# Mamba block with gated linear unit and a routed mixture-of-experts layer

A Trainium2 kernel in raw Bass, and a series of changes to it. Each change is traced through the code, then its result is given.

The kernel handles 32 sequences in turns of 16 scan steps; while one sequence is scanned, the next is prepared and the one before it is finished. Each engine has its own queue: tensor for matmuls and transposes, scalar for PSUM reads and activations, vector for scans, convolutions and routing, pool for inverse standard deviations, step sizes and indirect DMA, and sync for plain DMA. Constants such as `T_AT` and `CONV_SLOTS` fix at which step, and where within it, each piece of work enters a queue. Counting semaphores order the queues; `prep_full` and `prep_read` count 15 uses of `prbank` per sequence, and `post_full` and `post_read` count 12 uses of `pobank`. A last phase gathers tokens for 64 experts, runs each expert and scatters the results by accumulating DMA.

## The inputs

The reference program's inputs, by name, type and shape:

~~~text
L0_attn_x: float32 [32, 512, 256]
L0_attn_ln_g: float32 [256]
L0_attn_ln_b: float32 [256]
L0_attn_in_proj_w: float32 [1024, 256]
L0_attn_conv_w: float32 [512, 1, 4]
L0_attn_conv_b: float32 [512]
L0_attn_x_proj_w: float32 [48, 512]
L0_attn_dt_proj_w: float32 [512, 16]
L0_attn_dt_proj_b: float32 [512]
L0_attn_A_log: float32 [512, 16]
L0_attn_D: float32 [512]
L0_attn_out_proj_w: float32 [256, 512]
L0_attn_glu_w: float32 [512, 256]
L0_attn_glu_b: float32 [512]
L0_ffn_gate_w: float32 [256, 64]
L0_ffn_shared_gate_w: float32 [256, 1]
L0_ffn_shared_gate_up_w: float32 [256, 1024]
L0_ffn_shared_down_w: float32 [512, 256]
L0_ffn_expert_gate_up_w: float32 [64, 256, 256]
L0_ffn_expert_down_w: float32 [64, 128, 256]
~~~

## The kernel

This version passes the check below. Parts that the changes do not touch are left out, as marked.

~~~python
from contextlib import ExitStack
import concourse.bass as bass
from concourse import mybir
F32 = mybir.dt.float32
BF16 = mybir.dt.bfloat16
I32 = mybir.dt.int32
ACT = mybir.ActivationFunctionType
ALU = mybir.AluOpType
AX = mybir.AxisListType
P = 128
B, L, DM = 32, 512, 256
T = B * L
NT = L // P
FM = DM // P
DI = 2 * DM
J = DI // P
N = 16
R = 16
TAPS = 4
PAD = TAPS - 1
E, CAP, TOPK = 64, 128, 8
IS = 512
KS = IS // P
IE = 128
ROW = DM + E
TILES = T // P
EPS = 1e-5
HR = 4
PREP_T, PREP_X, PREP_Z, PREP_S, PREP_D, PREP_USES = 0, 2, 6, 10, 11, 15
(POST_M, POST_G, POST_V, POST_MT, POST_XT, POST_R, POST_SG,
 POST_SG2, POST_C, POST_SU, POST_SU2, POST_DN, POST_USES) = range(13)
def mamba_moe(nc, x, vectors, in_wT, conv_w, x_wT, dt_wT, a_log, out_wT, glu_wT, router_w, sgu_w, sdown_w, egu_w, edown_w, out, counts, table, ends):
    ctx = ExitStack()
    with ctx:
        def sb(name, shape, dt=F32):
            return ctx.enter_context(nc.sbuf_tensor(name, shape, dt))
        def sem(name):
            return ctx.enter_context(nc.semaphore(name))
# ... lines 39 to 62 left out
        c_all = sb("c_all", [P, 2, L])
        xin = sb("xin", [P, NT, DM])
        xn = sb("xn", [P, NT, DM])
        xnT = sb("xnT", [P, FM, L])
        xpad = sb("xpad", [P, J, PAD + L])
# ... lines 68 to 89 left out
        ab = xpad[:, :, PAD:PAD + L]
        sg = xn[:, :, :].rearrange("p a b -> p (a b)").rearrange("p (f l) -> p f l", f=FM)
        x2T, x1 = mT, xn
        outb = mT[:, :, :].rearrange("p f l -> p (f l)")
        negmax, esum, rsum, s8, eg, gate_s = (small[:, i, :] for i in range(6))
        tau, first, loc = (dt[0][:, 0, i * E:(i + 1) * E] for i in range(3))
        idx_tile = dt[0][:, 1, 0:E].bitcast(I32)
        ER = 4
        IR = 8
# ... lines 99 to 103 left out
        def pieces(buffer, start, count, width):
            whole = buffer[:, :, :].rearrange("p j l -> p (j l)")
            return [whole[:, start + i * width:start + (i + 1) * width] for i in range(count)]
# ... lines 107 to 115 left out
        ps = ctx.enter_context(nc.psum_tensor("ps", [P, 8, L], F32))
# ... lines 117 to 136 left out
        dt_ready = sem("dt_ready")
        x_summed, xs_ready = sem("x_summed"), sem("xs_ready")
        b_full, b_copied = sem("b_full"), sem("b_copied")
        c_full, c_copied = sem("c_full"), sem("c_copied")
# ... lines 141 to 176 left out
        def wait(eng, s, value):
            if not (isinstance(value, int) and value <= 0):
                eng.wait_ge(s, value)
        def wait_apart(eng, s, value):
            eng.wait_ge(s, value)
            if not isinstance(value, int):
                eng.sem_inc(passed, 1)
        @block.sync
        def _(sp):
            def load_x(b):
                sp.wait_ge(xs_ready, 16 * b)
                sp.dma_start(xin[:, :, :], at(x_v, b)).then_inc(x_loaded, 16)
            sp.dma_start(xin[:, :, :], x_v[0]).then_inc(x_loaded, 16)
            sp.wait_ge(cleared, 6)
            for dst, src in (
# ... lines 192 to 207 left out
            def at(v, q):
                return v[q] if isinstance(q, int) else v[bass.ds(q, 1)].squeeze(0)
# ... lines 210 to 226 left out
            def store_out(q):
                sp.wait_ge(post_read, q * POST_USES + POST_USES)
                sp.dma_start(at(out_v, q), outb.rearrange("p (i d) -> p i d", i=NT)).then_inc(out_stored, 16)
            def keep_x(p, h):
                sp.wait_ge(x_summed, p + 1)
                if not (isinstance(p, int) and p < 2):
                    sp.wait_ge(post_read, (p - 2) * POST_USES + POST_MT + 1)
                sp.dma_start(xs[h][:, :, :], xin[:, :, :]).then_inc(xs_ready, 16)
            keep_x(0, 0)
            load_x(1)
# ... lines 237 to 248 left out
            def weights(e, r):
                wait(sp, e_o, e - ER + 1)
                a, d = (egu_w[e], edown_w[e]) if isinstance(e, int) else (
                    egu_w[bass.ds(e, 1)].squeeze(0), edown_w[bass.ds(e, 1)].squeeze(0))
                sp.dma_start(ewg[r], a.rearrange("(f p) n -> p f n", p=P)).then_inc(e_weights[r], 16)
                sp.dma_start(ewd[r], d).then_inc(e_weights[r], 16)
# ... lines 255 to 266 left out
        def _(pool):
# ... lines 268 to 298 left out
            def scales(s, which, k):
                wait_apart(pool, s, 3 * k + 2)
                pool.tensor_scalar(rstd[:, which, :].unsqueeze(2), mv[:, which, :, 1:2], EPS, None, ALU.add)\
                    .then_inc(rstd_ready[which], 1)
                pool.wait_ge(rstd_ready[which], 2 * k + 1)
                pool.tensor_tensor(rstd[:, which, :], rstd[:, which, :], minus_half[:, :], ALU.pow)\
                    .then_inc(rstd_ready[which], 1)
            def add_norm(p):
                pool.wait_ge(ln0, 3 * p + 3)
                pool.tensor_tensor(xin[:, :, :], xin[:, :, :], xn[:, :, :], ALU.add).then_inc(x_summed, 1)
            def split_bc(p, h):
                wait_apart(pool, prep_read, PREP_USES * p + PREP_S + 1)
# ... lines 311 to 319 left out
            def step_sizes(p, h):
                pool.wait_ge(soft, 2 * p + 2)
                pool.tensor_tensor(dt[h][:, :, :], dt[h][:, :, :], ab, ALU.add).then_inc(dt_ready, 1)
            def step_inputs(p, h):
                pool.wait_ge(dt_ready, 2 * p + 1)
                pool.tensor_tensor(dtu[h][:, :, :], dt[h][:, :, :], xc[:, :, :], ALU.mult).then_inc(dt_ready, 1)
            def turn(b, h, prep, post, finish):
                for n in range(N):
                    if prep and n == 0:
                        scales(ln0, 0, b + 1)
                    if prep and n == 2:
                        add_norm(b + 1)
                        scales(ln1, 1, b + 1)
                    if post and n == LN2_SLOT:
                        scales(ln2, 2, b - 1)
                    if n < N - 2:
# ... lines 336 to 357 left out
            def gather_tile(e, r):
                wait_apart(pool, tile_ready, e + 1)
                pool.indirect_dma_start(out=tile_counts[r], out_offset=None, in_=tiles,
                                        in_offset=bass.IndirectOffsetOnAxis(ap=ring_tile[r], axis=0))\
                    .then_inc(t_gathered[r], 16)
# ... lines 363 to 367 left out
            def gather(e, r):
                pool.wait_ge(ring_ready, e + 1)
                if not (isinstance(e, int) and e < ER):
                    wait_apart(pool, e_res, e - ER + 1)
                pool.indirect_dma_start(out=got[r % ER], out_offset=None, in_=table,
                                        in_offset=bass.IndirectOffsetOnAxis(ap=ring_in[r], axis=0))\
                    .then_inc(e_gathered[r % ER], 16)
            def scatter(e, r):
                pool.wait_ge(e_res, e + 1)
                if not (isinstance(e, int) and e == 0):
                    wait_apart(pool, e_scattered, e * 16)
                pool.indirect_dma_start(out=out, out_offset=bass.IndirectOffsetOnAxis(ap=ring_out[r], axis=0),
                                        in_=res_e[r % ER], in_offset=None, compute_op=ALU.add).then_inc(e_scattered, 16)
            def expert(e, k):
                if not (isinstance(e, int) and e + AHEAD >= E):
                    gather(e + AHEAD, (k + AHEAD) % IR)
                scatter(e, k)
                if not (isinstance(e, int) and e + TILE_AHEAD >= E):
                    gather_tile(e + TILE_AHEAD, (k + TILE_AHEAD) % IR)
# ... lines 387 to 399 left out
        def _(act):
            act.wait_ge(loaded, 16 * LOADS)
            act.activation(neg_a[:, :, :], neg_a[:, :, :], ACT.Exp).then_inc(made, 1)
            def copy_b(g, n):
                act.wait_ge(b_full, g + 1)
                wait(act, input_ready, g - 1)
                act.copy(b_all[:, n % 2, :], bcbank).then_inc(b_copied, 1)
            def copy_c(g, n):
                act.wait_ge(c_full, g + 1)
                wait(act, readout_ready, g - 1)
                act.copy(c_all[:, n % 2, :], bcbank).then_inc(c_copied, 1)
# ... lines 411 to 420 left out
            def read_xnT(p, f):
                act.wait_ge(prep_full, p * PREP_USES + PREP_T + f + 1)
                act.activation(xnT[:, f, :], prbank, ACT.Identity, bias=b_sb[:, f:f + 1],
                               scale=g_sb[:, f:f + 1]).then_inc(prep_read, 1)
            def read_xp(p, j):
                act.wait_ge(prep_full, p * PREP_USES + PREP_X + j + 1)
                wait(act, dt_ready, 2 * p)
                act.copy(xpad[:, j, PAD:PAD + L], prbank).then_inc(prep_read, 1)
            def read_z(p, h, j):
                act.wait_ge(prep_full, p * PREP_USES + PREP_Z + j + 1)
                wait(act, post_full, (p - 2) * POST_USES + POST_M + 1)
                act.copy(sz[h][:, j, :], prbank).then_inc(prep_read, 1)
            def silus(p, h):
                act.wait_ge(prep_read, p * PREP_USES + PREP_Z + J)
                act.wait_ge(conv_step, (p + 1) * J * TAPS)
                act.activation(xc[:, :, :], xc[:, :, :], ACT.Silu).then_inc(xc_ready, 1)
                act.activation(sz[h][:, :, :], sz[h][:, :, :], ACT.Silu).then_inc(z_ready, 1)
            def read_xd(p):
                act.wait_ge(prep_full, p * PREP_USES + PREP_S + 1)
                wait(act, split, 4 * p)
                act.copy(xd[:, :], prbank).then_inc(prep_read, 1)
            def read_dt(p, h, j):
                act.wait_ge(prep_full, p * PREP_USES + PREP_D + j + 1)
                wait(act, state_ready, (p - 1) * N)
                act.activation(ab[:, j, :], prbank, ACT.Abs, bias=db_sb[:, j:j + 1])
                act.activation(dt[h][:, j, :], prbank, ACT.Relu, bias=db_sb[:, j:j + 1]).then_inc(prep_read, 1)
            def soft_exp(p):
                act.wait_ge(prep_read, p * PREP_USES + PREP_USES)
                act.activation(ab, ab, ACT.Exp, scale=-1.0).then_inc(soft, 1)
            def soft_log(p):
                act.wait_ge(soft, 2 * p + 1)
                act.activation(ab, ab, ACT.Ln, bias=1.0).then_inc(soft, 1)
            def gelu(q):
                act.wait_ge(post_full, q * POST_USES + POST_M + 1)
                wait(act, out_stored, 16 * q)
                act.activation(mT[:, :, :], pobank, ACT.Gelu).then_inc(post_read, 1)
            def glu_gate(q):
                wait(act, post_read, q * POST_USES)
                act.wait_ge(post_full, q * POST_USES + POST_G + 1)
                for f in range(FM):
                    i = act.activation(sg[:, f, :], pobank[:, f, :], ACT.Sigmoid, bias=gb_sb[:, FM + f:FM + f + 1])
                i.then_inc(post_read, 1)
            def read_x2T(q):
                act.wait_ge(post_full, q * POST_USES + POST_XT + 1)
                act.copy(x2T[:, :, :], pobank).then_inc(post_read, 1)
            def router_exp(q):
                act.wait_ge(route, q * ROUTES + 2)
                for i in range(NT):
                    act.activation(pr[:, i, :], lg[:, i, 0:E], ACT.Exp, bias=negmax[:, i:i + 1],
                                   accum_out=esum[:, i:i + 1])
                act.activation(eg.unsqueeze(2), lg[:, :, E:E + 1], ACT.Exp, scale=-1.0).then_inc(exp_ready, 1)
# ... lines 472 to 479 left out
            def read_gates(q, k):
                act.wait_ge(post_full, q * POST_USES + (POST_SG, POST_SG2)[k] + 1)
                act.copy(hid[:, 2 * k:2 * k + 2, :], pobank).then_inc(post_read, 1)
            def hid_silu(q):
                act.wait_ge(post_read, q * POST_USES + POST_SG2 + 1)
                act.activation(hid[:, :, :], hid[:, :, :], ACT.Silu).then_inc(hid_ready, 1)
            def prep_at(p, h, at):
                for f in range(FM):
                    if at == T_AT[f]:
                        read_xnT(p, f)
                for j in range(J):
                    if at == X_AT[j]:
                        read_xp(p, j)
                    if at == Z_AT[j]:
# ... lines 494 to 498 left out
                if at == PX_AT[1]:
                    read_xd(p)
                if at == SOFT_AT[0]:
                    soft_exp(p)
                if at == SOFT_AT[1]:
                    soft_log(p)
            def post_at(q, h, at):
                if at == M_AT[3]:
                    gelu(q)
                if at == G_AT[1]:
                    glu_gate(q)
                if at == XT_AT:
                    read_x2T(q)
                if at == EXP_AT:
                    router_exp(q)
                if at == SG_AT[1]:
                    read_gates(q, 0)
                if at == C_AT:
                    read_counts(q, h)
                if at == SG_AT[3]:
                    read_gates(q, 1)
                if at == HID_AT:
# ... lines 521 to 523 left out
                def others(at):
                    if prep:
                        prep_at(p, 1 - h, at)
                    if post:
                        post_at(q, 1 - h, at)
# ... lines 529 to 556 left out
            def copy_rows(e, r):
                act.wait_ge(e_t, e + 1)
                wait(act, e_gu, e - 1)
                act.copy(geT[r % 2], ps[:, r % 2, 0:DM].rearrange("p (f n) -> p f n", f=FM)).then_inc(e_tc, 1)
            def gate(e, r):
                act.wait_ge(e_gu, e + 1)
                wait(act, e_hid, e - 1)
                act.activation(act_e[r % 2], ps[:, 2 + r % 2, 0:IE], ACT.Silu).then_inc(e_act, 1)
# ... lines 565 to 577 left out
        def _(pe):
            def one_row(h, row):
                return pe.matmul(bcbank, onehot[:, row:row + 1].broadcast_to([P, P]), parts[h][:, :],
                                 start=True, stop=True)
            def broadcast_b(g, h, n):
                wait(pe, c_copied, g - 1 if not isinstance(g, int) or g > 2 else g)
                if isinstance(g, int) and g == 3:
                    pe.wait_ge(b_copied, 3)
                one_row(h, n).then_inc(b_full, 1)
            def broadcast_c(g, h, n):
                last = isinstance(g, int) and g == B * N - 1
                pe.wait_ge(b_copied, g + 1 if last else g + 2)
                if last:
                    pe.wait_ge(c_copied, g)
                one_row(h, N + n).then_inc(c_full, 1)
            def start_y(b):
                pe.wait_ge(xc_ready, b + 1)
                wait(pe, y_read, b)
                for j in range(J):
                    pe.matmul(ybank[:, j, :], d_diag[:, j, :], xc[:, j, :], start=True, stop=False)
            def sum_states(g, n, j):
                if j == 0:
                    pe.wait_ge(readout_ready, g + 1)
                i = pe.matmul(ybank[:, j, :], ident[:, :], hs[:, n % HR, j, :], start=False, stop=(n == N - 1))
                if j == J - 1:
                    i.then_inc(summed, 1)
            def use_prep(p, u):
                wait(pe, prep_read, p * PREP_USES + u)
            def turn_xn(p, f):
                pe.wait_ge(ln1, 3 * p + 3)
                use_prep(p, PREP_T + f)
                for i in range(NT):
                    m = pe.transpose(prbank[:, i * P:(i + 1) * P], xn[:, i, f * P:(f + 1) * P], ident[:, :])
                m.then_inc(prep_full, 1)
            def project_in(p, u, col):
# ... lines 613 to 626 left out
            def project_dt(p, j):
                if j == 0:
                    pe.wait_ge(prep_read, p * PREP_USES + PREP_S + 1)
                use_prep(p, PREP_D + j)
                pe.matmul(prbank, w_dt[:, j * P:(j + 1) * P], xd[0:2 * R, :], start=True, stop=True)\
                    .then_inc(prep_full, 1)
            def use_post(q, u):
                wait(pe, post_read, q * POST_USES + u)
# ... lines 635 to 653 left out
            def turn_m(q):
                use_post(q, POST_MT)
                for i in range(NT):
                    for f in range(FM):
                        m = pe.transpose(po_tok[:, i, f * P:(f + 1) * P], sg[:, f, i * P:(i + 1) * P], ident[:, :])
                m.then_inc(post_full, 1)
# ... lines 660 to 671 left out
                                      start=(f == 0), stop=(f == FM - 1))
                m.then_inc(post_full, 1)
            def count(q):
                pe.wait_ge(route, q * ROUTES + MASK_STEP)
                use_post(q, POST_C)
                for i in range(NT):
                    at = (NT - 1 - i) * P
                    m = pe.matmul(pobank[0:E, 0, :], maskb[:, i, :], steps_tri[:, at:at + L],
                                  start=(i == 0), stop=(i == NT - 1))
                m.then_inc(post_full, 1)
            def shared_up(q, u, block, k):
                if k == 0:
                    use_post(q, u)
                for f in range(FM):
                    m = pe.matmul(pobank[:, k, :], w_sgu[:, f, block * P:(block + 1) * P], x2T[:, f, :],
                                  start=(f == 0), stop=(f == FM - 1))
                if k == 1:
                    m.then_inc(post_full, 1)
            def shared_down(q, i):
                if i == 0:
                    use_post(q, POST_DN)
                for k in range(KS):
                    m = pe.matmul(po_tok[:, i, :], hid[:, k, i * P:(i + 1) * P], w_sd[:, k, :],
                                  start=(k == 0), stop=(k == KS - 1))
                if i == NT - 1:
                    m.then_inc(post_full, 1)
            def prep_at(p, at):
                for f in range(FM):
                    if at == T_AT[f]:
                        turn_xn(p, f)
                for j in range(J):
                    if at == X_AT[j]:
                        project_in(p, PREP_X + j, j)
                    if at == Z_AT[j]:
                        project_in(p, PREP_Z + j, J + j)
                    if at == D_AT[j]:
                        project_dt(p, j)
                for half in range(2):
                    if at == PX_AT[half]:
                        project_x(p, half)
            def post_at(q, h, at):
                for c in range(4):
                    if at == M_AT[c]:
                        project_out(q, h, c)
                for f in range(FM):
                    if at == G_AT[f]:
                        project_glu(q, POST_G, 1, f)
                    if at == V_AT[f]:
                        project_glu(q, POST_V, 0, f)
                if at == MT_AT:
                    turn_m(q)
                if at == XT_AT:
                    turn_x2(q)
                if at == R_AT:
                    logits(q)
                if at == C_AT:
                    count(q)
                for k in range(KS):
                    if at == SG_AT[k]:
                        shared_up(q, (POST_SG, POST_SG2)[k // 2], k, k % 2)
                    if at == SU_AT[k]:
                        shared_up(q, (POST_SU, POST_SU2)[k // 2], KS + k, k % 2)
                if at == DN_AT[0]:
                    shared_down(q, 0)
            def finish_at(q, at):
                for i in range(1, NT):
                    if at == DN_AT[i]:
                        shared_down(q, i)
            def turn(b, h, prep, post, finish):
                p, q = b + 1, b - 1
                def others(at):
                    if finish:
                        finish_at(q - 1, at)
                    if prep:
                        prep_at(p, at)
                    if post:
                        post_at(q, 1 - h, at)
                for n in range(N):
                    g = b * N + n
                    others((n, 1))
                    if n == 0:
                        start_y(b)
                    sum_states(g, n, 0)
                    if n < N - 3:
                        broadcast_b(g + 3, h, n + 3)
                    elif prep:
                        if n == N - 3:
                            pe.wait_ge(split, 4 * p + 4)
                        broadcast_b(g + 3, 1 - h, n + 3 - N)
                    sum_states(g, n, 1)
                    others((n, 2))
                    sum_states(g, n, 2)
                    if n < N - 2:
                        broadcast_c(g + 2, h, n + 2)
                    elif prep:
                        broadcast_c(g + 2, 1 - h, n + 2 - N)
                    sum_states(g, n, 3)
                    others((n, 3))
            pe.wait_ge(loaded, 16 * LOADS)
            pe.wait_ge(consts, 8)
            pe.wait_ge(made, MADE)
            places = [(n, k) for n in range(N) for k in (1, 2, 3)]
            for at in places:
                prep_at(0, at)
            pe.wait_ge(split, 4)
            for n in range(2):
                broadcast_b(n, 0, n)
                pe.wait_ge(b_copied, n + 1)
                one_row(0, N + n).then_inc(c_full, 1)
            pe.wait_ge(c_copied, 2)
            broadcast_b(2, 0, 2)
            turns(pe, turn)
            for at in places:
                finish_at(B - 2, at)
                post_at(B - 1, 1, at)
            for at in places:
                finish_at(B - 1, at)
            def turn_rows(e, r, turn):
                pe.wait_ge(e_gathered[r], turn * 16 + 16)
                wait(pe, e_tc, e - 1)
                for f in range(FM):
                    m = pe.transpose(ps[:, r % 2, f * P:(f + 1) * P], got[r][:, f * P:(f + 1) * P], ident[:, :])
                m.then_inc(e_t, 1)
            def gate_up(e, r, turn):
                pe.wait_ge(e_weights[r], turn * 32 + 32)
                pe.wait_ge(e_tc, e + 1)
                wait(pe, e_hid, e - 1)
                for half in range(2):
                    for f in range(FM):
                        m = pe.matmul(ps[:, 2 + r % 2, half * IE:(half + 1) * IE],
                                      ewg[r][:, f, half * IE:(half + 1) * IE], geT[r % 2][:, f, :],
                                      start=(f == 0), stop=(f == FM - 1))
                m.then_inc(e_gu, 1)
            def down(e, r):
                pe.wait_ge(e_hid, e + 1)
                wait(pe, e_res, e - 1)
                pe.matmul(ps[:, 4 + r % 2, 0:DM], hid_e[r % 2], ewd[r], start=True, stop=True).then_inc(e_o, 1)
            def experts(first, turn, count):
                for r in range(ER):
                    gate_up(first + r, r, turn)
                    if r + 1 < count:
                        turn_rows(first + r + 1, (r + 1) % ER, turn if r + 1 < ER else turn + 1)
                    down(first + r, r)
            turn_rows(0, 0, 0)
            experts(0, 0, ER + 1)
            with pe.Fori(1, E // ER - 1) as it:
                experts(it * ER, it, ER + 1)
            experts(E - ER, E // ER - 1, ER)
        @block.vector
        def _(dve):
            for k, t in enumerate((decay[:, :, :, 0:1], xpad[:, :, 0:PAD], cnt[1][:, L - 1:L])):
                dve.memset(t, 0.0).then_inc(made, 1)
            dve.wait_ge(loaded, 16 * LOADS)
            dve.wait_ge(made, 4)
            dve.tensor_scalar(neg_a[:, :, :], neg_a[:, :, :], -1.0, None, ALU.mult).then_inc(made, 1)
            dve.wait_ge(consts, 8)
            for j in range(J):
                dve.tensor_scalar(d_diag[:, j, :], ident[:, :], d_sb[:, j:j + 1], None, ALU.mult).then_inc(made, 1)
            def moments(s, which, k, src):
                for i in range(NT):
                    m = dve.bn_stats(stats[:, which, i, :], src[:, i, :])
                m.then_inc(s, 1)
                wait_apart(dve, s, 3 * k + 1)
                for i in range(NT):
                    m = dve.bn_aggr(mv[:, which, i, :], stats[:, which, i, :])
                m.then_inc(s, 1)
            def normalise(s, which, k, src, dst):
                dve.wait_ge(rstd_ready[which], 2 * k + 2)
                for i in range(NT):
                    m = dve.tensor_scalar(dst[:, i, 0:DM], src[:, i, :], mv[:, which, i, 0:1],
                                          rstd[:, which, i:i + 1], ALU.subtract, ALU.mult)
                m.then_inc(s, 1)
            def moments_x(p):
                dve.wait_ge(x_loaded, 16 * p + 16)
                moments(ln0, 0, p, xin)
            def norm_x(p):
                wait(dve, prep_full, (p - 1) * PREP_USES + PREP_T + FM)
                wait(dve, post_read, (p - 2) * POST_USES)
                normalise(ln0, 0, p, xin, xn)
                dve.wait_ge(ln0, 3 * p + 3)
                moments(ln1, 1, p, xn)
            def norm_again(p):
                dve.wait_ge(x_summed, p + 1)
                normalise(ln1, 1, p, xn, xn)
            def conv(p, j):
                dve.wait_ge(prep_read, p * PREP_USES + PREP_X + j + 1)
                if j == 0:
                    wait(dve, summed, (p - 1) * N + 1)
                dve.tensor_scalar(xc[:, j, :], xpad[:, j, 0:L], cw_sb[:, j, 0:1], cb_sb[:, j:j + 1],
                                  ALU.mult, ALU.add).then_inc(conv_step, 1)
                for k in range(1, TAPS):
                    dve.wait_ge(conv_step, (p * J + j) * TAPS + k)
                    dve.scalar_tensor_tensor(xc[:, j, :], xpad[:, j, k:k + L], cw_sb[:, j, k:k + 1], xc[:, j, :],
                                             ALU.mult, ALU.add).then_inc(conv_step, 1)
            def gate_y(q, h):
                dve.wait_ge(summed, (q + 1) * N)
                dve.wait_ge(z_ready, q + 1)
                dve.tensor_tensor(sz[h][:, :, :], ybank, sz[h][:, :, :], ALU.mult).then_inc(y_read, 1)
            def glu(q):
                dve.wait_ge(post_full, q * POST_USES + POST_V + 1)
                dve.wait_ge(post_read, q * POST_USES + POST_G + 1)
                for f in range(FM):
                    i = dve.scalar_tensor_tensor(sg[:, f, :], pobank[:, f, :], gb_sb[:, f:f + 1], sg[:, f, :],
                                                 ALU.add, ALU.mult)
                i.then_inc(post_read, 1)
            def add_m(q, h):
                dve.wait_ge(post_full, q * POST_USES + POST_MT + 1)
                dve.wait_ge(xs_ready, 16 * q + 16)
                dve.tensor_tensor(x1[:, :, :], po_tok, xs[h][:, :, :], ALU.add).then_inc(post_read, 1)
            def moments_x1(q):
                dve.wait_ge(post_read, q * POST_USES + POST_MT + 1)
                moments(ln2, 2, q, x1)
            def norm_x1(q):
                wait(dve, rows_stored, 16 * q)
                normalise(ln2, 2, q, x1, rows)
            def read_logits(q):
                dve.wait_ge(post_full, q * POST_USES + POST_R + 1)
                dve.tensor_copy(lg[:, :, :], pobank[:, 0, :].rearrange("p (i c) -> p i c", i=NT)[:, :, 0:E + 1])\
                    .then_inc(post_read, 1)
                dve.wait_ge(post_read, q * POST_USES + POST_R + 1)
                dve.tensor_reduce(negmax, lg[:, :, 0:E], AX.X, ALU.max, negate=True).then_inc(route, 2)
            def choose(q):
                at = [q * ROUTES + 2]
                def link(i):
                    i.then_inc(route, 1)
                    at[0] = at[0] + 1
                    wait_apart(dve, route, at[0])
                def wide(t, w):
                    return t.unsqueeze(2).broadcast_to([P, NT, w])
                dve.wait_ge(exp_ready, q + 1)
                dve.reciprocal(rsum, esum)
                link(dve.tensor_scalar(gate_s, eg, 1.0, None, ALU.add))
                dve.reciprocal(gate_s, gate_s)
                link(dve.tensor_tensor(pr[:, :, :], pr[:, :, :], wide(rsum, E), ALU.mult))
                for i in range(NT):
                    k = dve.max(top[:, i, :], pr[:, i, :])
                link(k)
                for i in range(NT):
                    dve.match_replace(rep[:, i, :], top[:, i, :], pr[:, i, :], -1.0)
                link(dve.tensor_reduce(s8, top[:, :, :], AX.X, ALU.add))
                dve.reciprocal(s8, s8)
                link(dve.tensor_tensor(rep[:, :, :], rep[:, :, :], pr[:, :, :], ALU.not_equal))
                link(dve.tensor_copy(maskb[:, :, :], rep[:, :, :]))
                link(dve.tensor_tensor(pr[:, :, :], pr[:, :, :], rep[:, :, :], ALU.mult))
                dve.tensor_tensor(rows[:, :, DM:ROW], pr[:, :, :], wide(s8, E), ALU.mult).then_inc(route, 1)
            def mul_up(q, k):
                dve.wait_ge(post_full, q * POST_USES + POST_SU + k + 1)
                if k == 0:
                    dve.wait_ge(hid_ready, q + 1)
                dve.tensor_tensor(hid[:, 2 * k:2 * k + 2, :], pobank, hid[:, 2 * k:2 * k + 2, :], ALU.mult)\
                    .then_inc(post_read, 1)
            def add_shared(q):
                dve.wait_ge(post_full, q * POST_USES + POST_DN + 1)
                for i in range(NT):
                    k = dve.scalar_tensor_tensor(outb[:, i * DM:(i + 1) * DM], po_tok[:, i, :], gate_s[:, i:i + 1],
                                                 x1[:, i, :],
                                                 ALU.mult, ALU.add)
                k.then_inc(post_read, 1)
            def after_step(q, h, n):
                if n == UP_SLOTS[0]:
                    mul_up(q, 0)
                if n == UP_SLOTS[1]:
                    mul_up(q, 1)
                if n == GLU_SLOT:
                    glu(q)
                if n == ADD_SLOT:
                    add_m(q, h)
                    moments_x1(q)
                if n == LN2_SLOT:
                    norm_x1(q)
                if n == LOGIT_SLOT:
                    read_logits(q)
                if n == CHOOSE_SLOT:
                    choose(q)
            def turn(b, h, prep, post, finish):
                p, q = b + 1, b - 1
                for n in range(N):
                    g = b * N + n
                    dve.wait_ge(decay_ready, g + 1)
                    dve.wait_ge(input_ready, g + 1)
                    dve.tensor_tensor_scan(hs[:, n % HR].rearrange("p j l -> p (j l)"),
                                           decay[:, n % 2].rearrange("p j l -> p (j l)"),
                                           hs[:, n % HR].rearrange("p j l -> p (j l)"), 0.0, ALU.mult, ALU.add)\
                        .then_inc(state_ready, 1)
                    if post:
                        if n == 0:
                            gate_y(q, 1 - h)
                    dve.wait_ge(state_ready, g + 1)
                    dve.wait_ge(c_copied, g + 1)
                    dve.tensor_tensor(hs[:, n % HR], hs[:, n % HR],
                                      c_all[:, n % 2, :].unsqueeze(1).broadcast_to([P, J, L]), ALU.mult)\
                        .then_inc(readout_ready, 1)
                    if finish and n == END_SLOT:
                        add_shared(q - 1)
                    if prep:
                        if n == 1:
                            norm_x(p)
                        if n == 2:
                            norm_again(p)
                        for j in range(J):
                            if n == CONV_SLOTS[j]:
                                conv(p, j)
                    if post:
                        after_step(q, 1 - h, n)
                    if n == N - 1 and not (isinstance(b, int) and b + 2 >= B):
                        moments_x(p + 1)
            moments_x(0)
            norm_x(0)
            norm_again(0)
            for j in range(J):
                conv(0, j)
            moments_x(1)
            turns(dve, turn)
            add_shared(B - 2)
            gate_y(B - 1, 1)
            for n in range(N):
                after_step(B - 1, 1, n)
            def find_tiles(c):
                es = slice(c * CHUNK, (c + 1) * CHUNK)
                dve.wait_ge(ends_back[c], 16)
                dve.tensor_scalar(ends3[:, es, :], ends3[:, es, :], slot[:, 0:1], None, ALU.is_le)\
                    .then_inc(slot_step, 1)
                dve.wait_ge(slot_step, 5 * c + 1)
                dve.tensor_reduce(tau[:, es], ends3[:, es, :], AX.X, ALU.add).then_inc(slot_step, 1)
                dve.wait_ge(slot_step, 5 * c + 2)
                dve.tensor_scalar(first[:, es], tau[:, es], float(P), None, ALU.mult).then_inc(slot_step, 1)
                dve.scalar_tensor_tensor(loc[:, es], tau[:, es], float(TILES - 1), row_of[:, es], ALU.min, ALU.add)\
                    .then_inc(slot_step, 1)
                dve.wait_ge(slot_step, 5 * c + 4)
                dve.tensor_copy(idx_tile[:, es], loc[:, es]).then_inc(slot_step, 1)
                dve.wait_ge(slot_step, 5 * c + 5)
            def tile_index(e, k):
                dve.tensor_copy(ring_tile[k], idx_tile[:, bass.ds(e, 1)]).then_inc(tile_ready, 1)
            def find_token(e, k, turn):
                dve.wait_ge(t_gathered[k], turn * 16 + 16)
                dve.tensor_scalar(tile_counts[k], tile_counts[k], slot[:, 0:1], None, ALU.is_le).then_inc(find_step, 1)
                dve.wait_ge(find_step, 3 * e + 1)
                dve.tensor_reduce(token[k % 2], tile_counts[k], AX.X, ALU.add).then_inc(find_step, 1)
                dve.wait_ge(find_step, 3 * e + 2)
                dve.tensor_tensor(token[k % 2], token[k % 2], first[:, bass.ds(e, 1)], ALU.add)\
                    .then_inc(find_step, 1)
                dve.wait_ge(find_step, 3 * e + 3)
                dve.tensor_scalar(ring_in[k], token[k % 2], float(T - 1), None, ALU.min)
                wait(dve, e_scattered, (e - IR + 1) * 16)
                dve.tensor_scalar(ring_out[k], token[k % 2], slot_pad[:, 0:1], None, ALU.min)\
                    .then_inc(ring_ready, 1)
            def expert(e, k):
                r = k % ER
                dve.wait_ge(e_act, e + 1)
                wait(dve, e_o, e - 1)
                dve.tensor_tensor(hid_e[r % 2], ps[:, 2 + r % 2, IE:2 * IE], act_e[r % 2], ALU.mult).then_inc(e_hid, 1)
                dve.wait_ge(e_o, e + 1)
                dve.wait_ge(ring_ready, e + 1)
                dve.tensor_scalar(res_e[r], ps[:, 4 + r % 2, 0:DM], got[r][:, bass.ds(e + DM, 1)], None, ALU.mult)\
                    .then_inc(e_res, 1)
            def step(e, k, turn):
                expert(e, k)
                if not (isinstance(e, int) and e + AHEAD + 1 >= E):
                    find_token(e + AHEAD + 1, (k + AHEAD + 1) % IR, turn if k + AHEAD + 1 < IR else turn + 1)
                if not (isinstance(e, int) and e + TILE_AHEAD + 1 >= E):
                    tile_index(e + TILE_AHEAD + 1, (k + TILE_AHEAD + 1) % IR)
            dve.wait_ge(consts, 8)
            find_tiles(0)
            for e in range(TILE_AHEAD + 1):
                tile_index(e, e)
            add_shared(B - 1)
            for e in range(AHEAD + 1):
                find_token(e, e, 0)
            for e in range(IR):
                step(e, e, 0)
                if 1 <= e < CHUNKS:
                    find_tiles(e)
            with dve.Fori(1, E // IR - 1) as it:
                for k in range(IR):
                    step(it * IR + k, k, it)
            for e in range(E - IR, E):
                step(e, e % IR, E // IR - 1)
CHUNK = 16
CHUNKS = E // CHUNK
AHEAD, TILE_AHEAD = 3, 6
ROUTES, MASK_STEP = 10, 8
CONSTS, MADE = 9, 9
LOADS = 14
T_AT = (2, 3), (3, 1)
X_AT = (3, 3), (4, 2), (5, 1), (5, 3)
CONV_SLOTS = 5, 5, 6, 8
Z_AT = (6, 2), (7, 1), (7, 2), (8, 1)
SILU_AT = (8, 3)
PX_AT = (9, 2), (9, 3)
D_AT = (10, 1), (10, 2), (11, 1), (11, 2)
SPLIT_SLOT = 11
SOFT_AT = (11, 3), (12, 2)
STEP_SLOT = 12
DTU_SLOT = 13
M_AT = (1, 2), (1, 3), (1, 3), (2, 1)
G_AT = (3, 2), (3, 3)
V_AT = (4, 1), (4, 3)
GLU_SLOT = 6
MT_AT = (7, 1)
ADD_SLOT = 7
LN2_SLOT = 8
XT_AT = (8, 3)
R_AT = (9, 2)
LOGIT_SLOT = 10
EXP_AT = (10, 3)
CHOOSE_SLOT = 11
SG_AT = (10, 3), (11, 1), (11, 3), (12, 1)
C_AT = (12, 2)
HID_AT = (13, 2)
SU_AT = (13, 1), (13, 2), (14, 3), (15, 1)
UP_SLOTS = 14, 15
DN_AT = (15, 3), (0, 1), (0, 1), (0, 1)
END_SLOT = 1
def kernel(**inputs):
    import concourse.bacc as bacc
    import numpy as np
    from concourse.bass_utils import run_bass_kernel_spmd as run
    nc = bacc.Bacc("TRN2", target_bir_lowering=False, num_devices=1)
    a, f = "L0_attn_", "L0_ffn_"
    vectors = np.concatenate([np.asarray(inputs[a + v]).reshape(-1, P).T for v in (
        "ln_g", "ln_b", "conv_b", "dt_proj_b", "D", "glu_b")], axis=1)
    laid = {
        "x": inputs[a + "x"], "vectors": vectors,
        "in_wT": np.asarray(inputs[a + "in_proj_w"]).T, "conv_w": inputs[a + "conv_w"],
        "x_wT": np.asarray(inputs[a + "x_proj_w"]).T, "dt_wT": np.asarray(inputs[a + "dt_proj_w"]).T,
        "a_log": inputs[a + "A_log"], "out_wT": np.asarray(inputs[a + "out_proj_w"]).T,
        "glu_wT": np.asarray(inputs[a + "glu_w"]).T,
        "router_w": np.concatenate([inputs[f + "gate_w"], inputs[f + "shared_gate_w"]], axis=1),
        "sgu_w": inputs[f + "shared_gate_up_w"], "sdown_w": inputs[f + "shared_down_w"],
        "egu_w": inputs[f + "expert_gate_up_w"], "edown_w": inputs[f + "expert_down_w"],
    }
    arrays, args = {}, []
    for name, v in laid.items():
        v = np.ascontiguousarray(v)
        arrays[name] = v
        args.append(nc.dram_tensor(name, v.shape, mybir.dt.from_np(v.dtype), kind="ExternalInput").ap())
    args.append(nc.dram_tensor("out", [T + CAP, DM], F32, kind="ExternalOutput").ap())
    args.append(nc.dram_tensor("counts", [E, T], F32, kind="Internal").ap())
    args.append(nc.dram_tensor("table", [T, ROW], F32, kind="Internal").ap())
    args.append(nc.dram_tensor("ends", [E * TILES], F32, kind="Internal").ap())
    mamba_moe(nc, *args)
    r = run(nc, [arrays], core_ids=[0])
    return r.results[0]["out"][0:T].reshape(B, L, DM)
~~~

## The check

Each version is built for the chip and then run in the instruction-level simulator with its race detector on. The run must end, and the outputs must be finite and agree with the reference within bounds. A version can fail by a data race (a PSUM bank conflict among them), a semaphore race, a deadlock, NaN or inf, wrong values, a read of memory that it has not written, or a refusal by the build. The simulator fills memory that was never written with NaN and refuses most reads of bytes that still belong to an earlier tile.

## Change 1, to the kernel above

~~~diff
--- before.py
+++ after.py
@@ -1052,8 +1052,8 @@
 ROUTES, MASK_STEP = 10, 8
 CONSTS, MADE = 9, 9
 LOADS = 14
-T_AT = (2, 3), (3, 1)
-X_AT = (3, 3), (4, 2), (5, 1), (5, 3)
+T_AT = (3, 1), (3, 3)
+X_AT = (4, 1), (4, 3), (5, 2), (6, 1)
 CONV_SLOTS = 5, 5, 6, 8
 Z_AT = (6, 2), (7, 1), (7, 2), (8, 1)
 SILU_AT = (8, 3)
@@ -1065,7 +1065,7 @@
 DTU_SLOT = 13
 M_AT = (1, 2), (1, 3), (1, 3), (2, 1)
 G_AT = (3, 2), (3, 3)
-V_AT = (4, 1), (4, 3)
+V_AT = (4, 2), (4, 3)
 GLU_SLOT = 6
 MT_AT = (7, 1)
 ADD_SLOT = 7
~~~

The change moves the `xn` transposes, the four X projections and the first V projection to later places within a turn. Two things are to be checked: whether both `turn_xn` calls have read `xn` before `glu_gate` writes `sg` over the same bytes, and whether each `conv` can get its `prep_read` count in its slot without a cycle of waits.

`sg` is a view of `xn`, and `turn_xn(p, 1)` now stands at (3, 3), as does `glu_gate(q)`. On the scalar queue `others` calls `prep_at` before `post_at`, so `read_xnT(p, 1)` comes ahead of `glu_gate`. It waits for `prep_full` 15p + 2, the increment on the last transpose of `turn_xn(p, 1)`. The Trainium skill's TensorE page has matmuls complete in program order, so both calls have read `xn` before `sg` is written.

`conv(p, j)` waits for `prep_read` 15p + 3 + j. Slot 5 needs the reads at (4, 1) and (4, 3). Before (4, 3) the tensor queue awaits `readout_ready` 16b + 5, `c_copied` 16b + 6 and `b_copied` 16b + 8; those copies await `readout_ready` 16b + 4, and the vector queue issues these readouts before slot 5; they also await `input_ready` 16b + 6, which scan 5 has itself awaited.

Slot 6 needs (5, 2), behind `readout_ready` 16b + 6 and `c_copied` 16b + 7. Slot 8 needs (6, 1), behind `b_copied` 16b + 9, whose copy awaits `input_ready` 16b + 7, as scan 6 does. None of these counts comes from a later vector instruction. The first V projection stays behind G and ahead of the second, which has not moved.

Verdict: it passes the check.

Result: the version passed the check.

## Change 2, to the kernel above

~~~diff
--- before.py
+++ after.py
@@ -1065,7 +1065,7 @@
 DTU_SLOT = 13
 M_AT = (1, 2), (1, 3), (1, 3), (2, 1)
 G_AT = (3, 2), (3, 3)
-V_AT = (4, 1), (4, 3)
+V_AT = (4, 2), (4, 3)
 GLU_SLOT = 6
 MT_AT = (7, 1)
 ADD_SLOT = 7
~~~

The change moves the first of the two V projections on the tensor engine from place (4, 1) to place (4, 2). Two things are to be checked: whether the V projections write `pobank` only after `glu_gate` has read it, and whether both are issued, first half before second, before the `post_full` count that `glu` awaits in `GLU_SLOT`.

`glu_gate` reads `pobank` on the scalar queue at (3, 3), and its last activation brings `post_read` to 12q + 2, after `gelu` gave 12q + 1. The V calls carry `POST_V`, 2, and `use_post(q, u)` makes a use u wait for 12q + u; the diff touches neither function. Between (4, 1) and (4, 2) the tensor queue issues `sum_states(g, n, 0)`, `broadcast_b` and `sum_states(g, n, 1)`, then `project_in` at (4, 2). These write `ybank`, `bcbank` and `prbank`, so the order of `pobank` users stays M, G, V, MT.

`post_at` issues V for f = 0 at (4, 2) and for f = 1 at (4, 3), in one queue. `glu` waits in slot 6 for `post_full` 12q + 3. Ahead of (4, 3) the queue awaits `readout_ready` 16b + 5, `c_copied` 16b + 6 and `b_copied` 16b + 8. Those copies await `readout_ready` 16b + 4 and `input_ready` 16b + 6. The vector queue has issued those readouts, and scan 5 has awaited that input, before it reaches `glu`. No wait leads back to `glu`.

Verdict: it passes the check.

Result: the version passed the check.

## Change 3, on top of change 1

~~~diff
--- before.py
+++ after.py
@@ -758,14 +758,14 @@
                         if n == N - 3:
                             pe.wait_ge(split, 4 * p + 4)
                         broadcast_b(g + 3, 1 - h, n + 3 - N)
-                    sum_states(g, n, 1)
+                    sum_states(b, n, 1)
                     others((n, 2))
-                    sum_states(g, n, 2)
+                    sum_states(b, n, 2)
                     if n < N - 2:
                         broadcast_c(g + 2, h, n + 2)
                     elif prep:
                         broadcast_c(g + 2, 1 - h, n + 2 - N)
-                    sum_states(g, n, 3)
+                    sum_states(b, n, 3)
                     others((n, 3))
             pe.wait_ge(loaded, 16 * LOADS)
             pe.wait_ge(consts, 8)
@@ -849,6 +849,7 @@
                 wait(dve, post_read, (p - 2) * POST_USES)
                 normalise(ln0, 0, p, xin, xn)
                 dve.wait_ge(ln0, 3 * p + 3)
+                dve.tensor_tensor(xin[:, :, :], xin[:, :, :], xn[:, :, :], ALU.add).then_inc(x_summed, 1)
                 moments(ln1, 1, p, xn)
             def norm_again(p):
                 dve.wait_ge(x_summed, p + 1)
~~~

The change passes `b` in place of `g` to `sum_states` for `j` of 1 to 3, and adds to `norm_x` a vector addition of `xn` into `xin` that increments `x_summed`. Two things are to be checked: whether `sum_states` uses its first argument only when `j` is 0, and whether `xin` receives `xn` once per sequence, with each `x_summed` count marking that finished sum.

`sum_states` uses its first argument in one line, `pe.wait_ge(readout_ready, g + 1)`, under `if j == 0:`. The matmul takes only `n` and `j`. The call for `j` 0 still passes `g`, and its wait for 16b + n + 1 stands ahead of the other three in the same queue. Passing `b` for `j` 1 to 3 changes nothing.

The last increment of `normalise` brings `ln0` to 3p + 3. The new vector line waits for that count and adds `xn` into `xin`. `add_norm` on the pool queue waits for the same `ln0` 3p + 3 and performs the same addition in place. For p = 0 both are released at `ln0` 3. The vector addition increments `x_summed`, which `add_norm` does not await, and the vector addition does not await `add_norm`. The Trainium skill's architecture page says that engines run in parallel and synchronize only through semaphores. The pool therefore reads `xin` while the vector engine writes it: a data race.

`x_summed` also rises by 2 per sequence, so `norm_again(1)` would find its count of 2 early. That wait belongs to the next sequence, so the clash on `xin` comes first.

Verdict: it fails with a data race.

Result: the version failed with a data race.

~~~text
RaceCondition: Single-core race (core 0)
READ(xin) without proper synchronization with prior op WRITE(xin) which is DVE instruction #21, but this READ is only synchronized with DVE instructions through #20.
Prior Instruction I-5496 : DVE TensorTensor wait:S[ln0]>=3 out=[dt.float32@xin_set:[[1024, 128], [1, 1024]]] in=[dt.float32@xin_set:[[1024, 128], [1, 1024]], dt.float32@xn_set:[[1024, 128], [1, 1024]]] op=AluOpType.add  update:S[x_summed]++1
Current Instruction I-330 :  PL TensorTensor wait:S[ln0]>=3 out=[dt.float32@xin_set:[[1024, 128], [1, 1024]]] in=[dt.float32@xin_set:[[1024, 128], [1, 1024]], dt.float32@xn_set:[[1024, 128], [1, 1024]]] op=AluOpType.add  update:S[x_summed]++1
~~~
